# A change to a kernel

A Trainium2 kernel in Tile. Each change is traced through the code before it is run; then its result is given, and at the end why.

## The inputs

The reference program's inputs, by name, type and shape:

~~~text
L0_attn_x: float32 [8, 256, 128]
L0_attn_w_kv_down: float32 [128, 128]
L0_attn_w_kv_up: float32 [128, 2048]
L0_attn_w_q: float32 [128, 1024]
L0_attn_w_out: float32 [1024, 128]
L0_ffn_Wqkv: float32 [6, 128, 3072]
L0_ffn_q_scale: float32 [6, 64]
L0_ffn_k_scale: float32 [6, 64]
L0_ffn_Wo: float32 [6, 1024, 128]
L0_ffn_ln_g: float32 [6, 128]
L0_ffn_ln_b: float32 [6, 128]
L0_ffn_W1: float32 [6, 128, 682]
L0_ffn_b1: float32 [6, 682]
L0_ffn_W2: float32 [6, 341, 128]
L0_ffn_b2: float32 [6, 128]
~~~

## The kernel

This version passes the check below.

~~~python
from contextlib import ExitStack
import numpy as np
import concourse.bass as bass
import concourse.tile as tile
from concourse import mybir
from concourse.masks import make_identity
from concourse._compat import with_exitstack
F32 = mybir.dt.float32
FR = mybir.dt.float32r
BF = mybir.dt.bfloat16
I32 = mybir.dt.int32
AF = mybir.ActivationFunctionType
ALU = mybir.AluOpType
AX = mybir.AxisListType
PSUM = bass.MemoryType.PSUM
P = 128
NB, T, C = 8, 256, 128
H, D = 16, 64
HD = H * D
NL = 6
FF = 341
W = 32
MASKED = -1.0e30
QK_SCALE = 8.0
RSQRT_SEED = 1597463007.0
def _shape_constants():
    f = np.float32
    half = np.arange(0, D, 2, dtype=f)
    inv_freq = (f(1.0) / np.power(f(10000.0), half / f(D))).astype(f)
    t = np.arange(T, dtype=f)
    freqs = (t[:, None] * inv_freq[None, :]).astype(f)
    base = ((half + f(0.4 * D)) / f(1.4 * D)).astype(f)
    power = ((t - f(T // 2)) / f(W // 2)).astype(f)
    scale = np.power(base[None, :], power[:, None]).astype(f)
    inv = (f(1.0) / scale).astype(f)
    cos, sin = np.cos(freqs).astype(f), np.sin(freqs).astype(f)
    rot = np.zeros((T, 2, 2, 2, D // 2), f)
    for i, sc in enumerate((scale * f(QK_SCALE), inv)):
        rot[:, i, 0, 0] = rot[:, i, 0, 1] = cos * sc
        rot[:, i, 1, 0] = sin * sc
        rot[:, i, 1, 1] = -sin * sc
    rot = rot.reshape(2, P, 2, 2 * D).transpose(1, 0, 2, 3).copy()
    q, j = np.arange(P)[:, None] % W, np.arange(W)[None, :]
    own = np.where(j <= q, f(0), f(MASKED)).astype(f)
    prev = np.where(j >= q, f(0), f(MASKED)).astype(f)
    first = prev.copy()
    first[:W] = MASKED
    lm = np.zeros((P, 2, 2, 8, W), f)
    lm[:, 0, 0], lm[:, 1, 0] = first[:, None], prev[:, None]
    lm[:, :, 1] = own[:, None, None]
    causal = np.where(np.arange(P)[None, :] <= np.arange(P)[:, None], f(0), f(MASKED)).astype(f)
    return {"rot": rot, "local_mask": lm.reshape(P, 1024), "causal_mask": np.concatenate([causal, causal], 1)}
@with_exitstack
def kernel_body(
    ctx: ExitStack, tc: tile.TileContext, x, wd, wup, wq, wout,
    wqkv, q_scale, k_scale, wo, ln_g, ln_b, w1, b1, w2, b2,
    rot_c, lmask_c, cmask_c, out,
):
    nc = tc.nc
    V, S, G, TE, SY = nc.vector, nc.scalar, nc.gpsimd, nc.tensor, nc.sync
    const = ctx.enter_context(tc.tile_pool(name="const", bufs=1))
    ident = const.tile([P, P], F32, name="ident")
    make_identity(nc, ident)
    ident_b = const.tile([P, P], BF, name="ident_b")
    V.tensor_copy(ident_b, ident)
    neg_half = const.tile([P, 2], F32, name="neg_half")
    G.memset(neg_half, -0.5)
    lmask = const.tile([P, 2, 512], BF, name="lmask")
    cmask = const.tile([P, 2, P], BF, name="cmask")
    with tc.tile_pool(name="cload", bufs=1) as cl:
        lm_f = cl.tile([P, 1024], F32, name="lm_f")
        SY.dma_start(lm_f, lmask_c)
        V.tensor_copy(lmask.rearrange("p a b -> p (a b)"), lm_f)
        cm_f = cl.tile([P, 256], F32, name="cm_f")
        SY.dma_start(cm_f, cmask_c)
        V.tensor_copy(cmask.rearrange("p a b -> p (a b)"), cm_f)
    xcur = [const.tile([P, 2, C], F32, name=f"xcur{b}") for b in range(NB)]
    resid = [const.tile([P, 2, C], F32, name=f"resid{b}") for b in range(NB)]
    kbd_bufs = [const.tile([P, 8, 2, T], F32, name=f"kbd{i}") for i in range(2)]
    for kb in kbd_bufs:
        G.memset(kb[0:64, :, 1, :], 0.0)
        G.memset(kb[64:128, :, 0, :], 0.0)
    small = ctx.enter_context(tc.tile_pool(name="small", bufs=4))
    xp = ctx.enter_context(tc.tile_pool(name="xp", bufs=2))
    ps_mm = ctx.enter_context(tc.tile_pool(name="ps_mm", bufs=3, space=PSUM))
    ps_tr = ctx.enter_context(tc.tile_pool(name="ps_tr", bufs=2, space=PSUM))
    ps_s = ctx.enter_context(tc.tile_pool(name="ps_s", bufs=1, space=PSUM))
    ps_o = ctx.enter_context(tc.tile_pool(name="ps_o", bufs=1, space=PSUM))
    def split(hi, lo, src, eng=None):
        S.copy(hi, src)
        (eng or V).tensor_tensor(lo, src, hi.bitcast(F32), ALU.subtract)
    def mm3(ps, lh, ll, rh, rl):
        TE.matmul(ps, lh, rh, start=True, stop=False)
        TE.matmul(ps, lh, rl, start=False, stop=False)
        TE.matmul(ps, ll, rh, start=False, stop=True)
    def layer_norm(dst, src):
        st = small.tile([P, 2, 6], F32, name="ln_st")
        mv = small.tile([P, 2, 2], F32, name="ln_mv")
        for t in range(2):
            V.bn_stats(st[:, t, :], src[:, t, :])
            V.bn_aggr(mv[:, t, :], st[:, t, :])
        ve = small.tile([P, 2], F32, name="ln_ve")
        G.tensor_scalar(ve, mv[:, :, 1], 1.0e-5, None, ALU.add)
        rs = small.tile([P, 2], F32, name="ln_rs")
        G.tensor_tensor(rs, ve, neg_half, ALU.pow)
        for t in range(2):
            V.tensor_scalar(dst[:, t, :], src[:, t, :], mv[:, t, 0:1], rs[:, t : t + 1], ALU.subtract, ALU.mult)
    def transposed_split(src, shift):
        ps = ps_tr.tile([P, T], F32, name="xt_ps", tag="tr")
        for t in range(2):
            TE.transpose(ps[:, t * P : (t + 1) * P], src[:, t, :], ident)
        hi = xp.tile([P, T], FR, name="xt_h")
        lo = xp.tile([P, T], FR, name="xt_l")
        if not shift:
            split(hi, lo, ps)
            return hi, lo
        G.memset(hi[64:128, 0:1].bitcast(F32), 0.0)
        G.memset(lo[64:128, 0:1].bitcast(F32), 0.0)
        split(hi[0:64, :], lo[0:64, :], ps[0:64, :])
        split(hi[64:128, 1:T], lo[64:128, 1:T], ps[64:128, 0 : T - 1])
        return hi, lo
    for b in range(NB):
        SY.dma_start(resid[b], x[b].rearrange("(t p) c -> p t c", p=P))
        layer_norm(xcur[b], resid[b])
    with tc.tile_pool(name="wA", bufs=1) as wa, tc.tile_pool(name="stA", bufs=2) as sta, \
            tc.tile_pool(name="actA", bufs=1) as aa, tc.tile_pool(name="pA", bufs=3) as pa:
        def load_split(name, src, n):
            hi = wa.tile([P, n], FR, name=name + "_h")
            lo = wa.tile([P, n], FR, name=name + "_l")
            for c0 in range(0, n, 1024):
                m = min(1024, n - c0)
                st = sta.tile([P, 1024], F32, name="stA_t")
                SY.dma_start(st[:, :m], src[:, c0 : c0 + m])
                split(hi[:, c0 : c0 + m], lo[:, c0 : c0 + m], st[:, :m])
            return hi, lo
        wd_s = load_split("wd", wd, C)
        wq_s = load_split("wq", wq, HD)
        wup_s = load_split("wup", wup, 2 * HD)
        wout_t = wa.tile([P, 8, C], F32, name="wout_t")
        SY.dma_start(wout_t, wout.rearrange("(k p) c -> p k c", p=P))
        for b in range(NB):
            xh, xl = transposed_split(xcur[b], False)
            ps = ps_mm.tile([P, T], F32, name="lat_ps", tag="mm")
            mm3(ps, wd_s[0], wd_s[1], xh, xl)
            lh = pa.tile([P, T], FR, name="lat_h")
            ll = pa.tile([P, T], FR, name="lat_l")
            split(lh, ll, ps)
            kbd = kbd_bufs[b % 2]
            qT = aa.tile([P, 8, T], F32, name="qT_a")
            v = aa.tile([P, 2, H, D], F32, name="v_a")
            for c in range(4):
                ps = ps_mm.tile([P, 2, T], F32, name="qa_ps", tag="mm")
                for i in range(2):
                    cs = slice((2 * c + i) * P, (2 * c + i + 1) * P)
                    mm3(ps[:, i, :], wq_s[0][:, cs], wq_s[1][:, cs], xh, xl)
                S.activation(qT[:, 2 * c : 2 * c + 2, :], ps, AF.Copy, scale=D ** -0.5)
                ps = ps_mm.tile([P, 2, T], F32, name="ka_ps", tag="mm")
                for i in range(2):
                    cs = slice((2 * c + i) * P, (2 * c + i + 1) * P)
                    mm3(ps[:, i, :], wup_s[0][:, cs], wup_s[1][:, cs], lh, ll)
                V.tensor_copy(kbd[0:64, 2 * c : 2 * c + 2, 0, :], ps[0:64])
                S.copy(kbd[64:128, 2 * c : 2 * c + 2, 1, :], ps[64:128])
            for t in range(2):
                for j in range(2):
                    ps = ps_mm.tile([P, 8, D], F32, name="va_ps", tag="mm")
                    cs = slice(HD + j * 512, HD + (j + 1) * 512)
                    ts_ = slice(t * P, (t + 1) * P)
                    mm3(ps, lh[:, ts_], ll[:, ts_], wup_s[0][:, cs], wup_s[1][:, cs])
                    V.tensor_copy(v[:, t, j * 8 : (j + 1) * 8, :], ps)
            yT = aa.tile([P, 8, T], F32, name="yT")
            for hp in range(8):
                sps = ps_s.tile([P, 2, 512], F32, name="sa_ps", tag="s")
                TE.matmul(sps[:, 0, 0:256].rearrange("p (h k) -> p h k", h=2), ident_b, cmask, start=True, stop=False)
                TE.matmul(sps[:, 0, 0:256].rearrange("p (h k) -> p h k", h=2), qT[:, hp, 0:P], kbd[:, hp, :, 0:P], start=False, stop=True)
                TE.matmul(sps[:, 1, :].rearrange("p (h k) -> p h k", h=2), qT[:, hp, P:T], kbd[:, hp, :, :], start=True, stop=False)
                TE.matmul(sps[:, 1, :].rearrange("p (h k) -> p h k", h=2)[:, :, P:T], ident_b, cmask, start=False, stop=True)
                mx = small.tile([P, 2, 2], F32, name="mx_a")
                V.tensor_reduce(mx[:, 0, :], sps[:, 0, 0:256].rearrange("p (h k) -> p h k", h=2), AX.X, ALU.max)
                V.tensor_reduce(mx[:, 1, :], sps[:, 1, :].rearrange("p (h k) -> p h k", h=2), AX.X, ALU.max)
                nm = small.tile([P, 2, 2], F32, name="nm_a")
                V.tensor_scalar(nm, mx, -1.0, None, ALU.mult)
                e = pa.tile([P, 768], F32, name="e_a")
                sm = small.tile([P, 2, 2], F32, name="sm_a")
                ev = [e[:, 0:256].rearrange("p (h k) -> p h k", h=2), e[:, 256:768].rearrange("p (h k) -> p h k", h=2)]
                for t in range(2):
                    n = P * (t + 1)
                    for h in range(2):
                        S.activation(ev[t][:, h, :], sps[:, t, h * n : (h + 1) * n], AF.Exp, bias=nm[:, t, h : h + 1], accum_out=sm[:, t, h : h + 1])
                rs = small.tile([P, 2, 2], F32, name="rs_a")
                V.reciprocal(rs, sm)
                for t in range(2):
                    n = P * (t + 1)
                    G.tensor_tensor(ev[t], ev[t], rs[:, t, :, None].to_broadcast([P, 2, n]), ALU.mult)
                pT = pa.tile([P, 2, 3, P], F32, name="pT_a")
                for h in range(2):
                    tp = ps_tr.tile([P, 3, P], F32, name="pTa_ps", tag="tr")
                    TE.transpose(tp[:, 0, :], ev[0][:, h, :], ident)
                    TE.transpose(tp[:, 1, :], ev[1][:, h, 0:P], ident)
                    TE.transpose(tp[:, 2, :], ev[1][:, h, P:T], ident)
                    (S.copy if h else V.tensor_copy)(pT[:, h], tp)
                yps = ps_o.tile([P, T], F32, name="y_ps", tag="o")
                for h in range(2):
                    TE.matmul(yps[h * 64 : (h + 1) * 64, :], v[:, 0, 2 * hp + h, :], pT[:, h, 0:2, :].rearrange("p a b -> p (a b)"), start=True, stop=False)
                    TE.matmul(yps[h * 64 : (h + 1) * 64, P:T], v[:, 1, 2 * hp + h, :], pT[:, h, 2, :], start=False, stop=True)
                V.tensor_copy(yT[:, hp, :], yps)
            ops = ps_o.tile([P, 2, C], F32, name="oa_ps", tag="o")
            for t in range(2):
                for hp in range(8):
                    TE.matmul(ops[:, t, :], yT[:, hp, t * P : (t + 1) * P], wout_t[:, hp, :], start=hp == 0, stop=hp == 7)
            V.tensor_tensor(resid[b], ops, resid[b], ALU.add)
    wl = ctx.enter_context(tc.tile_pool(name="wl", bufs=1))
    stg = ctx.enter_context(tc.tile_pool(name="stg", bufs=3))
    act = ctx.enter_context(tc.tile_pool(name="act", bufs=2))
    vwp = ctx.enter_context(tc.tile_pool(name="vwp", bufs=3))
    rot = const.tile([P, 2, 2, 2 * D], F32, name="rot")
    SY.dma_start(rot, rot_c)
    def prep(l):
        w = {}
        w["qk_h"] = wl.tile([P, 2048], FR, name="wqk_h")
        w["qk_l"] = wl.tile([P, 2048], FR, name="wqk_l")
        for c0 in range(0, 2048, 1024):
            st = stg.tile([P, 1024], F32, name="stg_t", tag="stg_t")
            SY.dma_start(st, wqkv[l][:, c0 : c0 + 1024])
            split(w["qk_h"][:, c0 : c0 + 1024], w["qk_l"][:, c0 : c0 + 1024], st)
        wv = stg.tile([P, 1024], F32, name="stg_t", tag="stg_t")
        SY.dma_start(wv, wqkv[l][:, 2048:3072])
        wot = stg.tile([P, 8, C], F32, name="wo_t", tag="stg_t")
        SY.dma_start(wot, wo[l].rearrange("(k p) c -> p k c", p=P))
        wvT = stg.tile([P, 8, C], F32, name="wvT", tag="stg_t")
        for i in range(2):
            tp = ps_tr.tile([P, 4, P], F32, name="wv_ps", tag="tr")
            for j in range(4):
                TE.transpose(tp[:, j, :], wv[:, (4 * i + j) * P : (4 * i + j + 1) * P], ident)
            S.copy(wvT[:, 4 * i : 4 * i + 4, :], tp)
        w["v_h"] = wl.tile([P, 4, 512], FR, name="wv_h")
        w["v_l"] = wl.tile([P, 4, 512], FR, name="wv_l")
        for g in range(4):
            ps = ps_mm.tile([P, 4, C], F32, name="wvo_ps", tag="mm")
            for k in range(4):
                h = 4 * k + g
                r = slice((h % 2) * 64, (h % 2) * 64 + 64)
                TE.matmul(ps[:, k, :], wvT[r, h // 2, :], wot[r, h // 2, :], start=True, stop=True)
            pf = ps.rearrange("p k c -> p (k c)")
            split(w["v_h"][:, g, :], w["v_l"][:, g, :], pf)
        gb = wl.tile([P, 2], F32, name="gb")
        SY.dma_start(gb[:, 0:1], ln_g[l].rearrange("(c o) -> c o", o=1))
        SY.dma_start(gb[:, 1:2], ln_b[l].rearrange("(c o) -> c o", o=1))
        w1t = stg.tile([P, 6, P], F32, name="w1_t", tag="stg_t")
        b1t = wl.tile([P, 6], F32, name="b1_t")
        w["w2"] = wl.tile([P, 3, C], F32, name="w2_t")
        G.memset(w1t, 0.0)
        G.memset(b1t, 0.0)
        G.memset(w["w2"][:, 2, :], 0.0)
        for i in range(2):
            SY.dma_start(w1t[:, 3 * i : 3 * i + 2, :], w1[l][:, i * FF : i * FF + 256].rearrange("c (k f) -> c k f", f=P))
            SY.dma_start(w1t[:, 3 * i + 2, 0:85], w1[l][:, i * FF + 256 : (i + 1) * FF])
            SY.dma_start(b1t[:, 3 * i : 3 * i + 2], b1[l][i * FF : i * FF + 256].rearrange("(k f) -> f k", f=P))
            SY.dma_start(b1t[0:85, 3 * i + 2 : 3 * i + 3], b1[l][i * FF + 256 : (i + 1) * FF].rearrange("(f o) -> f o", o=1))
        SY.dma_start(w["w2"][:, 0:2, :], w2[l][0:256].rearrange("(k f) c -> f k c", f=P))
        SY.dma_start(w["w2"][0:85, 2, :], w2[l][256:FF])
        ps = ps_o.tile([P, 6], F32, name="b1_ps", tag="o")
        for k in range(6):
            TE.matmul(ps[:, k : k + 1], w1t[:, k, :], gb[:, 1:2], start=True, stop=True)
        w["b1"] = wl.tile([P, 6], F32, name="b1g")
        V.tensor_tensor(w["b1"], ps, b1t, ALU.add)
        w["w1_h"] = wl.tile([P, 6, P], FR, name="w1_h")
        w["w1_l"] = wl.tile([P, 6, P], FR, name="w1_l")
        V.tensor_scalar(w1t, w1t, gb[:, 0:1], None, ALU.mult)
        split(w["w1_h"], w["w1_l"], w1t)
        w["b2"] = wl.tile([P, C], F32, name="b2_t")
        SY.dma_start(w["b2"], b2[l].rearrange("(o c) -> o c", o=1).to_broadcast([P, C]))
        w["rot"] = wl.tile([P, 2, 2, 2 * D], F32, name="rot_l")
        sc = wl.tile([P, 2, D], F32, name="sc_t")
        SY.dma_start(sc[:, 0, :], q_scale[l].rearrange("(o c) -> o c", o=1).to_broadcast([P, D]))
        SY.dma_start(sc[:, 1, :], k_scale[l].rearrange("(o c) -> o c", o=1).to_broadcast([P, D]))
        for t in range(2):
            for i in range(2):
                V.tensor_tensor(w["rot"][:, t, i, :].rearrange("p (j d) -> p j d", j=2), rot[:, t, i, :].rearrange("p (j d) -> p j d", j=2),
                                sc[:, i, None, :].to_broadcast([P, 2, D]), ALU.mult)
        return w
    def rsqrt(dst, src, n):
        xs = small.tile([P, n], F32, name="rq_x")
        V.tensor_scalar(xs, src, 1.0e-24, None, ALU.max)
        V.tensor_scalar(dst.bitcast(I32), xs.bitcast(I32), -0.5, RSQRT_SEED, ALU.mult, ALU.add)
        nx = small.tile([P, n], F32, name="rq_n")
        V.tensor_scalar(nx, xs, -0.5, None, ALU.mult)
        t = small.tile([P, n], F32, name="rq_t")
        for _ in range(3):
            V.tensor_tensor(t, dst, dst, ALU.mult)
            V.tensor_tensor(t, t, nx, ALU.mult)
            V.scalar_tensor_tensor(dst, t, 1.5, dst, ALU.add, ALU.mult)
    def attention(l, b, w, kbd):
        xh, xl = transposed_split(xcur[b], True)
        x1 = act.tile([P, 2, C], F32, name="x1")
        vw_prev = None
        for t in range(2):
            tok = slice(t * P, (t + 1) * P)
            ss = small.tile([P, 32], F32, name="ss")
            qr = act.tile([P, 2, 8, D], F32, name="qr")
            kr = act.tile([P, 2, 8, D], F32, name="kr", bufs=1)
            for j in range(4):
                ps = ps_mm.tile([P, 8, D], F32, name="qk_ps", tag="mm")
                cs = slice(j * 512, (j + 1) * 512)
                mm3(ps, xh[:, tok], xl[:, tok], w["qk_h"][:, cs], w["qk_l"][:, cs])
                sq = act.tile([P, 8, D], F32, name="sq")
                S.activation(sq, ps, AF.Square)
                V.tensor_reduce(ss[:, j * 8 : (j + 1) * 8], sq, AX.X, ALU.add)
                pr = act.tile([P, 8, 2, 2, 32], F32, name="pr")
                V.tensor_tensor(pr.rearrange("p h j a d -> p h j (a d)"), ps[:, :, None, :].to_broadcast([P, 8, 2, D]),
                                w["rot"][:, t, j // 2, :].rearrange("p (j d) -> p j d", j=2)[:, None].to_broadcast([P, 8, 2, D]), ALU.mult)
                dst = (qr, kr)[j // 2][:, j % 2].rearrange("p h (a d) -> p h a d", a=2)
                for a in range(2):
                    G.tensor_tensor(dst[:, :, a, :], pr[:, :, 0, a, :], pr[:, :, 1, 1 - a, :], ALU.add)
            rn = small.tile([P, 2, 16], F32, name="rn")
            rsqrt(rn.rearrange("p a b -> p (a b)"), ss, 32)
            krf = kr.rearrange("p a h d -> p (a h) d")
            G.tensor_tensor(krf, krf, rn[:, 1, :, None].to_broadcast([P, 16, D]), ALU.mult)
            qT = act.tile([P, 8, P], F32, name="qT")
            for i in range(2):
                tp = ps_tr.tile([P, 4, P], F32, name="qT_ps", tag="tr")
                for k in range(4):
                    TE.transpose(tp[:, k, :], qr[:, i, 2 * k : 2 * k + 2, :].rearrange("p h d -> p (h d)"), ident)
                S.copy(qT[:, 4 * i : 4 * i + 4, :], tp)
                tp = ps_tr.tile([P, 4, P], F32, name="kT_ps", tag="tr")
                for k in range(4):
                    TE.transpose(tp[:, k, :], kr[:, i, 2 * k : 2 * k + 2, :].rearrange("p h d -> p (h d)"), ident)
                S.copy(kbd[0:64, 4 * i : 4 * i + 4, 0, tok], tp[0:64])
                S.copy(kbd[64:128, 4 * i : 4 * i + 4, 1, tok], tp[64:128])
            vw = vwp.tile([P, 4, 4, C], F32, name="vw")
            for g in range(4):
                ps = ps_mm.tile([P, 512], F32, name="v_ps", tag="mm")
                mm3(ps, xh[:, tok], xl[:, tok], w["v_h"][:, g, :], w["v_l"][:, g, :])
                vs = act.tile([P, 512], F32, name="vs")
                S.copy(vs, ps)
                for i in range(4):
                    SY.dma_start(vw[g * 32 : (g + 1) * 32, i, :, :].rearrange("p k c -> p (k c)"), vs[i * 32 : (i + 1) * 32, :])
            sps = ps_s.tile([P, 2, 512], F32, name="s_ps", tag="s")
            for i in range(2):
                TE.matmul(sps[:, i, :], ident_b, lmask[:, t, :], start=True, stop=False)
            sv = sps.rearrange("p i (a h k) -> p i h a k", a=2, h=8)
            for hp in range(8):
                for wi in range(4):
                    r = slice(wi * 32, (wi + 1) * 32)
                    o = sv[r, hp // 4, 2 * (hp % 4) : 2 * (hp % 4) + 2]
                    k0 = t * P + wi * 32
                    last = hp % 4 == 3
                    if k0 == 0:
                        TE.matmul(o[:, :, 1, :], qT[:, hp, r], kbd[:, hp, :, 0:32], start=False, stop=last)
                    else:
                        TE.matmul(o, qT[:, hp, r], kbd[:, hp, :, k0 - 32 : k0 + 32].rearrange("p h (a k) -> p h a k", a=2), start=False, stop=last)
            mx = small.tile([P, 16], F32, name="mx")
            for i in range(2):
                V.tensor_reduce(mx[:, i * 8 : (i + 1) * 8], sv[:, i], AX.XY, ALU.max)
            nb = small.tile([P, 16], F32, name="nb")
            V.scalar_tensor_tensor(nb, mx, -1.0, rn[:, 0, :], ALU.mult, ALU.mult)
            e = act.tile([P, 2, 512], F32, name="e")
            sm = small.tile([P, 2, 8], F32, name="sm")
            e4 = e.rearrange("p i (a h k) -> p i h a k", a=2, h=8)
            for h in range(16):
                S.activation(e4[:, h // 8, h % 8], sv[:, h // 8, h % 8], AF.Exp, scale=rn[:, 0, h : h + 1], bias=nb[:, h : h + 1], accum_out=sm[:, h // 8, h % 8 : h % 8 + 1])
            rs = small.tile([P, 2, 8], F32, name="rs")
            V.reciprocal(rs, sm)
            pT = act.tile([P, 2, 2, 2, P], F32, name="pT")
            for i in range(2):
                ei = e[:, i, :].rearrange("p (a h k) -> p a h k", a=2, h=8)
                G.tensor_tensor(ei, ei, rs[:, i, None, :, None].to_broadcast([P, 2, 8, W]), ALU.mult)
                tp = ps_tr.tile([P, 2, 2, P], F32, name="pT_ps", tag="tr")
                for a in range(2):
                    for hh in range(2):
                        TE.transpose(tp[:, a, hh, :], e[:, i, (2 * a + hh) * P : (2 * a + hh + 1) * P], ident)
                V.tensor_copy(pT[:, i], tp)
            ops = ps_o.tile([P, C], F32, name="o_ps", tag="o")
            for a in (1, 0):
                for k in range(4):
                    for wi in range(4):
                        first = a == 1 and k == 0
                        if a == 0 and t == 0 and wi == 0:
                            continue
                        last = k == 3 and (a == 0 or (t == 0 and wi == 0))
                        r = slice(wi * 32, (wi + 1) * 32)
                        if a == 1:
                            vv = vw[:, wi, k, :]
                        else:
                            vv = vw[:, wi - 1, k, :] if wi else vw_prev[:, 3, k, :]
                        TE.matmul(ops[r, :], pT[:, k // 2, a, k % 2, r], vv, start=first, stop=last)
            vw_prev = vw
            V.tensor_tensor(x1[:, t, :], ops, xcur[b][:, t, :], ALU.add)
        return x1
    def ffn(l, b, w, x1):
        xs = act.tile([P, 2, C], F32, name="xs1")
        G.memset(xs[0:1, 0, 64:C], 0.0)
        SY.dma_start(xs[1:P, :, 64:C], x1[0 : P - 1, :, 64:C])
        SY.dma_start(xs[0:1, 1, 64:C], x1[P - 1 : P, 0, 64:C])
        SY.dma_start(xs[:, :, 0:64], x1[:, :, 0:64])
        xn = act.tile([P, 2, C], F32, name="xn1")
        layer_norm(xn, xs)
        hi, lo = transposed_split(xn, False)
        xb = act.tile([P, 2, C], F32, name="xb")
        G.tensor_tensor(xb, x1, w["b2"][:, None, :].to_broadcast([P, 2, C]), ALU.add)
        gT = act.tile([P, 3, T], F32, name="gT", bufs=1)
        for k in range(3):
            ps = ps_mm.tile([P, 2, T], F32, name="f_ps", tag="mm")
            for i in range(2):
                mm3(ps[:, i, :], w["w1_h"][:, 3 * i + k, :], w["w1_l"][:, 3 * i + k, :], hi, lo)
            ge = act.tile([P, T], F32, name="ge")
            S.activation(ge, ps[:, 1, :], AF.Gelu, bias=w["b1"][:, 3 + k : 4 + k])
            V.scalar_tensor_tensor(gT[:, k, :], ps[:, 0, :], w["b1"][:, k : k + 1], ge, ALU.add, ALU.mult)
        ops = ps_o.tile([P, 2, C], F32, name="f2_ps", tag="o")
        for t in range(2):
            for k in range(3):
                TE.matmul(ops[:, t, :], gT[:, k, t * P : (t + 1) * P], w["w2"][:, k, :], start=k == 0, stop=k == 2)
        if l < NL - 1:
            V.tensor_tensor(xcur[b], ops, xb, ALU.add)
        else:
            G.tensor_tensor(xb, xb, resid[b], ALU.add)
            V.tensor_tensor(xb, ops, xb, ALU.add)
            SY.dma_start(out[b].rearrange("(t p) c -> p t c", p=P), xb)
    for l in range(NL):
        w = prep(l)
        for b in range(NB):
            x1 = attention(l, b, w, kbd_bufs[b % 2])
            ffn(l, b, w, x1)
_INS = ['L0_attn_x', 'L0_attn_w_kv_down', 'L0_attn_w_kv_up', 'L0_attn_w_q', 'L0_attn_w_out', 'L0_ffn_Wqkv',
        'L0_ffn_q_scale', 'L0_ffn_k_scale', 'L0_ffn_Wo', 'L0_ffn_ln_g', 'L0_ffn_ln_b', 'L0_ffn_W1', 'L0_ffn_b1',
        'L0_ffn_W2', 'L0_ffn_b2']
def kernel(**inputs):
    import concourse.bacc as bacc
    from concourse.bass_utils import run_bass_kernel_spmd
    nc = bacc.Bacc("TRN2", target_bir_lowering=False, num_devices=1)
    arrays, args = {}, []
    named = [(n, np.ascontiguousarray(inputs[n])) for n in _INS] + list(_shape_constants().items())
    for name, a in named:
        arrays[f"in_{name}_dram"] = a
        args.append(nc.dram_tensor(f"in_{name}_dram", a.shape, mybir.dt.from_np(a.dtype), kind="ExternalInput").ap())
    args.append(nc.dram_tensor("out_0_dram", (NB, T, C), F32, kind="ExternalOutput").ap())
    with tile.TileContext(nc) as tc:
        kernel_body(tc, *args)
    r = run_bass_kernel_spmd(nc, [arrays], core_ids=[0])
    return r.results[0]["out_0_dram"]
~~~

## The check

Each version is built for the chip and then run in the instruction-level simulator with its race detector on. The run must end, and the outputs must be finite and agree with the reference within bounds. A version can fail by a data race, a semaphore race, a deadlock, NaN or inf, wrong values, a read of memory that it has not written, or a refusal by the build. The simulator fills memory that was never written with NaN and refuses most reads of bytes that still belong to an earlier tile. Tile gives a tile its slot at its first write; tiles of one tag take their slots in the order in which the code first writes them, while other ready work may be reordered; a deadlock over slots is found when the kernel is built.

## Change 1, to the kernel above

~~~diff
--- before.py
+++ after.py
@@ -21,6 +21,7 @@
 FF = 341
 W = 32
 MASKED = -1.0e30
+KRB = 1
 QK_SCALE = 8.0
 RSQRT_SEED = 1597463007.0
 def _shape_constants():
@@ -75,17 +76,19 @@
         SY.dma_start(cm_f, cmask_c)
         V.tensor_copy(cmask.rearrange("p a b -> p (a b)"), cm_f)
     xcur = [const.tile([P, 2, C], F32, name=f"xcur{b}") for b in range(NB)]
-    resid = [const.tile([P, 2, C], F32, name=f"resid{b}") for b in range(NB)]
+    dram = ctx.enter_context(tc.tile_pool(name="dram", bufs=1, space=bass.MemoryType.DRAM))
+    resid = [dram.tile([P, 2, C], F32, name=f"resid{b}") for b in range(NB)]
     kbd_bufs = [const.tile([P, 8, 2, T], F32, name=f"kbd{i}") for i in range(2)]
     for kb in kbd_bufs:
         G.memset(kb[0:64, :, 1, :], 0.0)
         G.memset(kb[64:128, :, 0, :], 0.0)
     small = ctx.enter_context(tc.tile_pool(name="small", bufs=4))
     xp = ctx.enter_context(tc.tile_pool(name="xp", bufs=2))
-    ps_mm = ctx.enter_context(tc.tile_pool(name="ps_mm", bufs=3, space=PSUM))
+    ps_mm = ctx.enter_context(tc.tile_pool(name="ps_mm", bufs=2, space=PSUM))
     ps_tr = ctx.enter_context(tc.tile_pool(name="ps_tr", bufs=2, space=PSUM))
-    ps_s = ctx.enter_context(tc.tile_pool(name="ps_s", bufs=1, space=PSUM))
+    ps_s = ctx.enter_context(tc.tile_pool(name="ps_s", bufs=2, space=PSUM))
     ps_o = ctx.enter_context(tc.tile_pool(name="ps_o", bufs=1, space=PSUM))
+    ps_f = ctx.enter_context(tc.tile_pool(name="ps_f", bufs=1, space=PSUM))
     def split(hi, lo, src, eng=None):
         S.copy(hi, src)
         (eng or V).tensor_tensor(lo, src, hi.bitcast(F32), ALU.subtract)
@@ -105,12 +108,12 @@
         G.tensor_tensor(rs, ve, neg_half, ALU.pow)
         for t in range(2):
             V.tensor_scalar(dst[:, t, :], src[:, t, :], mv[:, t, 0:1], rs[:, t : t + 1], ALU.subtract, ALU.mult)
-    def transposed_split(src, shift):
+    def transposed_split(src, shift, tag):
         ps = ps_tr.tile([P, T], F32, name="xt_ps", tag="tr")
         for t in range(2):
             TE.transpose(ps[:, t * P : (t + 1) * P], src[:, t, :], ident)
-        hi = xp.tile([P, T], FR, name="xt_h")
-        lo = xp.tile([P, T], FR, name="xt_l")
+        hi = xp.tile([P, T], FR, name="xt_h", tag="xt_h" + tag)
+        lo = xp.tile([P, T], FR, name="xt_l", tag="xt_l" + tag)
         if not shift:
             split(hi, lo, ps)
             return hi, lo
@@ -120,8 +123,9 @@
         split(hi[64:128, 1:T], lo[64:128, 1:T], ps[64:128, 0 : T - 1])
         return hi, lo
     for b in range(NB):
-        SY.dma_start(resid[b], x[b].rearrange("(t p) c -> p t c", p=P))
-        layer_norm(xcur[b], resid[b])
+        x_in = xp.tile([P, 2, C], F32, name="x_in", tag="x_in")
+        SY.dma_start(x_in, x[b].rearrange("(t p) c -> p t c", p=P))
+        layer_norm(xcur[b], x_in)
     with tc.tile_pool(name="wA", bufs=1) as wa, tc.tile_pool(name="stA", bufs=2) as sta, \
             tc.tile_pool(name="actA", bufs=1) as aa, tc.tile_pool(name="pA", bufs=3) as pa:
         def load_split(name, src, n):
@@ -139,7 +143,7 @@
         wout_t = wa.tile([P, 8, C], F32, name="wout_t")
         SY.dma_start(wout_t, wout.rearrange("(k p) c -> p k c", p=P))
         for b in range(NB):
-            xh, xl = transposed_split(xcur[b], False)
+            xh, xl = transposed_split(xcur[b], False, "f")
             ps = ps_mm.tile([P, T], F32, name="lat_ps", tag="mm")
             mm3(ps, wd_s[0], wd_s[1], xh, xl)
             lh = pa.tile([P, T], FR, name="lat_h")
@@ -169,14 +173,14 @@
                     V.tensor_copy(v[:, t, j * 8 : (j + 1) * 8, :], ps)
             yT = aa.tile([P, 8, T], F32, name="yT")
             for hp in range(8):
-                sps = ps_s.tile([P, 2, 512], F32, name="sa_ps", tag="s")
-                TE.matmul(sps[:, 0, 0:256].rearrange("p (h k) -> p h k", h=2), ident_b, cmask, start=True, stop=False)
-                TE.matmul(sps[:, 0, 0:256].rearrange("p (h k) -> p h k", h=2), qT[:, hp, 0:P], kbd[:, hp, :, 0:P], start=False, stop=True)
-                TE.matmul(sps[:, 1, :].rearrange("p (h k) -> p h k", h=2), qT[:, hp, P:T], kbd[:, hp, :, :], start=True, stop=False)
-                TE.matmul(sps[:, 1, :].rearrange("p (h k) -> p h k", h=2)[:, :, P:T], ident_b, cmask, start=False, stop=True)
+                sps = [ps_s.tile([P, 512], F32, name="sa_ps", tag="s") for _ in range(2)]
+                TE.matmul(sps[0][:, 0:256].rearrange("p (h k) -> p h k", h=2), ident_b, cmask, start=True, stop=False)
+                TE.matmul(sps[0][:, 0:256].rearrange("p (h k) -> p h k", h=2), qT[:, hp, 0:P], kbd[:, hp, :, 0:P], start=False, stop=True)
+                TE.matmul(sps[1].rearrange("p (h k) -> p h k", h=2), qT[:, hp, P:T], kbd[:, hp, :, :], start=True, stop=False)
+                TE.matmul(sps[1].rearrange("p (h k) -> p h k", h=2)[:, :, P:T], ident_b, cmask, start=False, stop=True)
                 mx = small.tile([P, 2, 2], F32, name="mx_a")
-                V.tensor_reduce(mx[:, 0, :], sps[:, 0, 0:256].rearrange("p (h k) -> p h k", h=2), AX.X, ALU.max)
-                V.tensor_reduce(mx[:, 1, :], sps[:, 1, :].rearrange("p (h k) -> p h k", h=2), AX.X, ALU.max)
+                V.tensor_reduce(mx[:, 0, :], sps[0][:, 0:256].rearrange("p (h k) -> p h k", h=2), AX.X, ALU.max)
+                V.tensor_reduce(mx[:, 1, :], sps[1].rearrange("p (h k) -> p h k", h=2), AX.X, ALU.max)
                 nm = small.tile([P, 2, 2], F32, name="nm_a")
                 V.tensor_scalar(nm, mx, -1.0, None, ALU.mult)
                 e = pa.tile([P, 768], F32, name="e_a")
@@ -185,7 +189,7 @@
                 for t in range(2):
                     n = P * (t + 1)
                     for h in range(2):
-                        S.activation(ev[t][:, h, :], sps[:, t, h * n : (h + 1) * n], AF.Exp, bias=nm[:, t, h : h + 1], accum_out=sm[:, t, h : h + 1])
+                        S.activation(ev[t][:, h, :], sps[t][:, h * n : (h + 1) * n], AF.Exp, bias=nm[:, t, h : h + 1], accum_out=sm[:, t, h : h + 1])
                 rs = small.tile([P, 2, 2], F32, name="rs_a")
                 V.reciprocal(rs, sm)
                 for t in range(2):
@@ -198,7 +202,7 @@
                     TE.transpose(tp[:, 1, :], ev[1][:, h, 0:P], ident)
                     TE.transpose(tp[:, 2, :], ev[1][:, h, P:T], ident)
                     (S.copy if h else V.tensor_copy)(pT[:, h], tp)
-                yps = ps_o.tile([P, T], F32, name="y_ps", tag="o")
+                yps = ps_f.tile([P, T], F32, name="y_ps", tag="f")
                 for h in range(2):
                     TE.matmul(yps[h * 64 : (h + 1) * 64, :], v[:, 0, 2 * hp + h, :], pT[:, h, 0:2, :].rearrange("p a b -> p (a b)"), start=True, stop=False)
                     TE.matmul(yps[h * 64 : (h + 1) * 64, P:T], v[:, 1, 2 * hp + h, :], pT[:, h, 2, :], start=False, stop=True)
@@ -207,7 +211,10 @@
             for t in range(2):
                 for hp in range(8):
                     TE.matmul(ops[:, t, :], yT[:, hp, t * P : (t + 1) * P], wout_t[:, hp, :], start=hp == 0, stop=hp == 7)
-            V.tensor_tensor(resid[b], ops, resid[b], ALU.add)
+            x_in = xp.tile([P, 2, C], F32, name="x_in2", tag="x_in")
+            SY.dma_start(x_in, x[b].rearrange("(t p) c -> p t c", p=P))
+            V.tensor_tensor(x_in, ops, x_in, ALU.add)
+            SY.dma_start(resid[b], x_in)
     wl = ctx.enter_context(tc.tile_pool(name="wl", bufs=1))
     stg = ctx.enter_context(tc.tile_pool(name="stg", bufs=3))
     act = ctx.enter_context(tc.tile_pool(name="act", bufs=2))
@@ -289,137 +296,174 @@
             V.tensor_tensor(t, dst, dst, ALU.mult)
             V.tensor_tensor(t, t, nx, ALU.mult)
             V.scalar_tensor_tensor(dst, t, 1.5, dst, ALU.add, ALU.mult)
-    def attention(l, b, w, kbd):
-        xh, xl = transposed_split(xcur[b], True)
-        x1 = act.tile([P, 2, C], F32, name="x1")
-        vw_prev = None
-        for t in range(2):
-            tok = slice(t * P, (t + 1) * P)
-            ss = small.tile([P, 32], F32, name="ss")
-            qr = act.tile([P, 2, 8, D], F32, name="qr")
-            kr = act.tile([P, 2, 8, D], F32, name="kr", bufs=1)
-            for j in range(4):
-                ps = ps_mm.tile([P, 8, D], F32, name="qk_ps", tag="mm")
-                cs = slice(j * 512, (j + 1) * 512)
-                mm3(ps, xh[:, tok], xl[:, tok], w["qk_h"][:, cs], w["qk_l"][:, cs])
-                sq = act.tile([P, 8, D], F32, name="sq")
-                S.activation(sq, ps, AF.Square)
-                V.tensor_reduce(ss[:, j * 8 : (j + 1) * 8], sq, AX.X, ALU.add)
-                pr = act.tile([P, 8, 2, 2, 32], F32, name="pr")
-                V.tensor_tensor(pr.rearrange("p h j a d -> p h j (a d)"), ps[:, :, None, :].to_broadcast([P, 8, 2, D]),
-                                w["rot"][:, t, j // 2, :].rearrange("p (j d) -> p j d", j=2)[:, None].to_broadcast([P, 8, 2, D]), ALU.mult)
-                dst = (qr, kr)[j // 2][:, j % 2].rearrange("p h (a d) -> p h a d", a=2)
-                for a in range(2):
-                    G.tensor_tensor(dst[:, :, a, :], pr[:, :, 0, a, :], pr[:, :, 1, 1 - a, :], ALU.add)
-            rn = small.tile([P, 2, 16], F32, name="rn")
-            rsqrt(rn.rearrange("p a b -> p (a b)"), ss, 32)
-            krf = kr.rearrange("p a h d -> p (a h) d")
-            G.tensor_tensor(krf, krf, rn[:, 1, :, None].to_broadcast([P, 16, D]), ALU.mult)
-            qT = act.tile([P, 8, P], F32, name="qT")
-            for i in range(2):
-                tp = ps_tr.tile([P, 4, P], F32, name="qT_ps", tag="tr")
-                for k in range(4):
-                    TE.transpose(tp[:, k, :], qr[:, i, 2 * k : 2 * k + 2, :].rearrange("p h d -> p (h d)"), ident)
-                S.copy(qT[:, 4 * i : 4 * i + 4, :], tp)
-                tp = ps_tr.tile([P, 4, P], F32, name="kT_ps", tag="tr")
-                for k in range(4):
-                    TE.transpose(tp[:, k, :], kr[:, i, 2 * k : 2 * k + 2, :].rearrange("p h d -> p (h d)"), ident)
-                S.copy(kbd[0:64, 4 * i : 4 * i + 4, 0, tok], tp[0:64])
-                S.copy(kbd[64:128, 4 * i : 4 * i + 4, 1, tok], tp[64:128])
-            vw = vwp.tile([P, 4, 4, C], F32, name="vw")
-            for g in range(4):
-                ps = ps_mm.tile([P, 512], F32, name="v_ps", tag="mm")
-                mm3(ps, xh[:, tok], xl[:, tok], w["v_h"][:, g, :], w["v_l"][:, g, :])
-                vs = act.tile([P, 512], F32, name="vs")
-                S.copy(vs, ps)
-                for i in range(4):
-                    SY.dma_start(vw[g * 32 : (g + 1) * 32, i, :, :].rearrange("p k c -> p (k c)"), vs[i * 32 : (i + 1) * 32, :])
-            sps = ps_s.tile([P, 2, 512], F32, name="s_ps", tag="s")
-            for i in range(2):
-                TE.matmul(sps[:, i, :], ident_b, lmask[:, t, :], start=True, stop=False)
-            sv = sps.rearrange("p i (a h k) -> p i h a k", a=2, h=8)
-            for hp in range(8):
+    class Unit:
+        pass
+    def stage_a(u):
+        l, b, t, w = u.l, u.b, u.t, u.w
+        if t == 0:
+            u.xt = transposed_split(xcur[b], True, "a")
+        else:
+            u.xt = u.prev.xt
+        xh, xl = u.xt
+        tok = slice(t * P, (t + 1) * P)
+        ss = small.tile([P, 32], F32, name="ss")
+        u.qr = act.tile([P, 2, 8, D], F32, name="qr")
+        u.kr = act.tile([P, 2, 8, D], F32, name="kr", bufs=KRB)
+        for j in (2, 3, 0, 1):
+            ps = ps_mm.tile([P, 8, D], F32, name="qk_ps", tag="mm")
+            cs = slice(j * 512, (j + 1) * 512)
+            mm3(ps, xh[:, tok], xl[:, tok], w["qk_h"][:, cs], w["qk_l"][:, cs])
+            sq = act.tile([P, 8, D], F32, name="sq")
+            S.activation(sq, ps, AF.Square)
+            pr = act.tile([P, 8, 2, 2, 32], F32, name="pr")
+            V.tensor_tensor(pr.rearrange("p h j a d -> p h j (a d)"), ps[:, :, None, :].to_broadcast([P, 8, 2, D]),
+                            w["rot"][:, t, j // 2, :].rearrange("p (j d) -> p j d", j=2)[:, None].to_broadcast([P, 8, 2, D]), ALU.mult)
+            V.tensor_reduce(ss[:, j * 8 : (j + 1) * 8], sq, AX.X, ALU.add)
+            dst = (u.qr, u.kr)[j // 2][:, j % 2].rearrange("p h (a d) -> p h a d", a=2)
+            for a in range(2):
+                G.tensor_tensor(dst[:, :, a, :], pr[:, :, 0, a, :], pr[:, :, 1, 1 - a, :], ALU.add)
+        u.rn = small.tile([P, 2, 16], F32, name="rn")
+        rsqrt(u.rn.rearrange("p a b -> p (a b)"), ss, 32)
+        for i, x_ in ((1, u.kr), (0, u.qr)):
+            xf = x_.rearrange("p a h d -> p (a h) d")
+            G.tensor_tensor(xf, xf, u.rn[:, i, :, None].to_broadcast([P, 16, D]), ALU.mult)
+        u.vw = vwp.tile([P, 4, 4, C], F32, name="vw")
+        for g in range(4):
+            ps = ps_mm.tile([P, 512], F32, name="v_ps", tag="mm")
+            mm3(ps, xh[:, tok], xl[:, tok], w["v_h"][:, g, :], w["v_l"][:, g, :])
+            vs = act.tile([P, 512], F32, name="vs")
+            S.copy(vs, ps)
+            for i in range(4):
+                SY.dma_start(u.vw[g * 32 : (g + 1) * 32, i, :, :].rearrange("p k c -> p (k c)"), vs[i * 32 : (i + 1) * 32, :])
+    def stage_b(u):
+        l, b, t, w = u.l, u.b, u.t, u.w
+        kbd = kbd_bufs[b % 2]
+        tok = slice(t * P, (t + 1) * P)
+        qT = act.tile([P, 8, P], F32, name="qT")
+        u.e = act.tile([P, 2, 512], F32, name="e")
+        for i in range(2):
+            tp = ps_tr.tile([P, 4, P], F32, name="kT_ps", tag="tr")
+            for k in range(4):
+                TE.transpose(tp[:, k, :], u.kr[:, i, 2 * k : 2 * k + 2, :].rearrange("p h d -> p (h d)"), ident)
+            S.copy(kbd[0:64, 4 * i : 4 * i + 4, 0, tok], tp[0:64])
+            S.copy(kbd[64:128, 4 * i : 4 * i + 4, 1, tok], tp[64:128])
+            tp = ps_tr.tile([P, 4, P], F32, name="qT_ps", tag="tr")
+            for k in range(4):
+                TE.transpose(tp[:, k, :], u.qr[:, i, 2 * k : 2 * k + 2, :].rearrange("p h d -> p (h d)"), ident)
+            S.copy(qT[:, 4 * i : 4 * i + 4, :], tp)
+            sps = ps_s.tile([P, 512], F32, name="s_ps", tag="s")
+            TE.matmul(sps, ident_b, lmask[:, t, :], start=True, stop=False)
+            sv = sps.rearrange("p (a h k) -> p h a k", a=2, h=8)
+            for hq in range(4):
+                hp = 4 * i + hq
                 for wi in range(4):
                     r = slice(wi * 32, (wi + 1) * 32)
-                    o = sv[r, hp // 4, 2 * (hp % 4) : 2 * (hp % 4) + 2]
+                    o = sv[r, 2 * hq : 2 * hq + 2]
                     k0 = t * P + wi * 32
-                    last = hp % 4 == 3
+                    last = hq == 3
                     if k0 == 0:
                         TE.matmul(o[:, :, 1, :], qT[:, hp, r], kbd[:, hp, :, 0:32], start=False, stop=last)
                     else:
                         TE.matmul(o, qT[:, hp, r], kbd[:, hp, :, k0 - 32 : k0 + 32].rearrange("p h (a k) -> p h a k", a=2), start=False, stop=last)
-            mx = small.tile([P, 16], F32, name="mx")
-            for i in range(2):
-                V.tensor_reduce(mx[:, i * 8 : (i + 1) * 8], sv[:, i], AX.XY, ALU.max)
-            nb = small.tile([P, 16], F32, name="nb")
-            V.scalar_tensor_tensor(nb, mx, -1.0, rn[:, 0, :], ALU.mult, ALU.mult)
-            e = act.tile([P, 2, 512], F32, name="e")
-            sm = small.tile([P, 2, 8], F32, name="sm")
-            e4 = e.rearrange("p i (a h k) -> p i h a k", a=2, h=8)
-            for h in range(16):
-                S.activation(e4[:, h // 8, h % 8], sv[:, h // 8, h % 8], AF.Exp, scale=rn[:, 0, h : h + 1], bias=nb[:, h : h + 1], accum_out=sm[:, h // 8, h % 8 : h % 8 + 1])
-            rs = small.tile([P, 2, 8], F32, name="rs")
+            nb = small.tile([P, 8], F32, name="nb")
+            V.tensor_reduce(nb, sv, AX.XY, ALU.max, negate=True)
+            sm = small.tile([P, 8], F32, name="sm")
+            ei = u.e[:, i, :]
+            e4 = ei.rearrange("p (a h k) -> p h a k", a=2, h=8)
+            for h in range(8):
+                S.activation(e4[:, h], sv[:, h], AF.Exp, bias=nb[:, h : h + 1], accum_out=sm[:, h : h + 1])
+            rs = small.tile([P, 8], F32, name="rs")
             V.reciprocal(rs, sm)
-            pT = act.tile([P, 2, 2, 2, P], F32, name="pT")
-            for i in range(2):
-                ei = e[:, i, :].rearrange("p (a h k) -> p a h k", a=2, h=8)
-                G.tensor_tensor(ei, ei, rs[:, i, None, :, None].to_broadcast([P, 2, 8, W]), ALU.mult)
-                tp = ps_tr.tile([P, 2, 2, P], F32, name="pT_ps", tag="tr")
-                for a in range(2):
-                    for hh in range(2):
-                        TE.transpose(tp[:, a, hh, :], e[:, i, (2 * a + hh) * P : (2 * a + hh + 1) * P], ident)
-                V.tensor_copy(pT[:, i], tp)
-            ops = ps_o.tile([P, C], F32, name="o_ps", tag="o")
-            for a in (1, 0):
-                for k in range(4):
-                    for wi in range(4):
-                        first = a == 1 and k == 0
-                        if a == 0 and t == 0 and wi == 0:
-                            continue
-                        last = k == 3 and (a == 0 or (t == 0 and wi == 0))
-                        r = slice(wi * 32, (wi + 1) * 32)
-                        if a == 1:
-                            vv = vw[:, wi, k, :]
-                        else:
-                            vv = vw[:, wi - 1, k, :] if wi else vw_prev[:, 3, k, :]
-                        TE.matmul(ops[r, :], pT[:, k // 2, a, k % 2, r], vv, start=first, stop=last)
-            vw_prev = vw
-            V.tensor_tensor(x1[:, t, :], ops, xcur[b][:, t, :], ALU.add)
-        return x1
-    def ffn(l, b, w, x1):
+            ea = ei.rearrange("p (a h k) -> p a h k", a=2, h=8)
+            G.tensor_tensor(ea, ea, rs[:, None, :, None].to_broadcast([P, 2, 8, W]), ALU.mult)
+    def stage_c(u):
+        l, b, t, w = u.l, u.b, u.t, u.w
+        pT = act.tile([P, 2, 2, 2, P], F32, name="pT")
+        for i in range(2):
+            tp = ps_tr.tile([P, 2, 2, P], F32, name="pT_ps", tag="tr")
+            for a in range(2):
+                for hh in range(2):
+                    TE.transpose(tp[:, a, hh, :], u.e[:, i, (2 * a + hh) * P : (2 * a + hh + 1) * P], ident)
+            V.tensor_copy(pT[:, i], tp)
+        ops = ps_o.tile([P, C], F32, name="o_ps", tag="o")
+        for a in (1, 0):
+            for k in range(4):
+                for wi in range(4):
+                    first = a == 1 and k == 0
+                    if a == 0 and t == 0 and wi == 0:
+                        continue
+                    last = k == 3 and (a == 0 or (t == 0 and wi == 0))
+                    r = slice(wi * 32, (wi + 1) * 32)
+                    if a == 1:
+                        vv = u.vw[:, wi, k, :]
+                    else:
+                        vv = u.vw[:, wi - 1, k, :] if wi else u.prev.vw[:, 3, k, :]
+                    TE.matmul(ops[r, :], pT[:, k // 2, a, k % 2, r], vv, start=first, stop=last)
+        if t == 0:
+            u.x1 = act.tile([P, 2, C], F32, name="x1")
+        else:
+            u.x1 = u.prev.x1
+        V.tensor_tensor(u.x1[:, t, :], ops, xcur[b][:, t, :], ALU.add)
+    def stage_f1(u):
+        x1, w = u.x1, u.w
         xs = act.tile([P, 2, C], F32, name="xs1")
         G.memset(xs[0:1, 0, 64:C], 0.0)
         SY.dma_start(xs[1:P, :, 64:C], x1[0 : P - 1, :, 64:C])
         SY.dma_start(xs[0:1, 1, 64:C], x1[P - 1 : P, 0, 64:C])
         SY.dma_start(xs[:, :, 0:64], x1[:, :, 0:64])
-        xn = act.tile([P, 2, C], F32, name="xn1")
-        layer_norm(xn, xs)
-        hi, lo = transposed_split(xn, False)
-        xb = act.tile([P, 2, C], F32, name="xb")
-        G.tensor_tensor(xb, x1, w["b2"][:, None, :].to_broadcast([P, 2, C]), ALU.add)
+        u.xn = act.tile([P, 2, C], F32, name="xn1")
+        layer_norm(u.xn, xs)
+        u.xb = act.tile([P, 2, C], F32, name="xb")
+        G.tensor_tensor(u.xb, x1, w["b2"][:, None, :].to_broadcast([P, 2, C]), ALU.add)
+        if u.l == NL - 1:
+            r = xp.tile([P, 2, C], F32, name="r_in", tag="x_in")
+            SY.dma_start(r, resid[u.b])
+            G.tensor_tensor(u.xb, u.xb, r, ALU.add)
+    def stage_f2(u):
+        l, b, w, xb = u.l, u.b, u.w, u.xb
+        hi, lo = transposed_split(u.xn, False, "f")
         gT = act.tile([P, 3, T], F32, name="gT", bufs=1)
         for k in range(3):
-            ps = ps_mm.tile([P, 2, T], F32, name="f_ps", tag="mm")
+            ps = ps_f.tile([P, 2, T], F32, name="f_ps", tag="f")
             for i in range(2):
                 mm3(ps[:, i, :], w["w1_h"][:, 3 * i + k, :], w["w1_l"][:, 3 * i + k, :], hi, lo)
             ge = act.tile([P, T], F32, name="ge")
             S.activation(ge, ps[:, 1, :], AF.Gelu, bias=w["b1"][:, 3 + k : 4 + k])
             V.scalar_tensor_tensor(gT[:, k, :], ps[:, 0, :], w["b1"][:, k : k + 1], ge, ALU.add, ALU.mult)
-        ops = ps_o.tile([P, 2, C], F32, name="f2_ps", tag="o")
+        ops = ps_f.tile([P, 2, C], F32, name="f2_ps", tag="f")
         for t in range(2):
             for k in range(3):
                 TE.matmul(ops[:, t, :], gT[:, k, t * P : (t + 1) * P], w["w2"][:, k, :], start=k == 0, stop=k == 2)
         if l < NL - 1:
             V.tensor_tensor(xcur[b], ops, xb, ALU.add)
         else:
-            G.tensor_tensor(xb, xb, resid[b], ALU.add)
             V.tensor_tensor(xb, ops, xb, ALU.add)
             SY.dma_start(out[b].rearrange("(t p) c -> p t c", p=P), xb)
-    for l in range(NL):
-        w = prep(l)
-        for b in range(NB):
-            x1 = attention(l, b, w, kbd_bufs[b % 2])
-            ffn(l, b, w, x1)
+    units = []
+    n = NL * NB * 2
+    lag_b, lag_c, lag_f1, lag_f2 = 1, 2, 3, 4
+    for s in range(n + lag_f2):
+        def at(lag):
+            return units[s - lag] if 0 <= s - lag < n else None
+        if s < n:
+            u = Unit()
+            u.l, u.b, u.t = s // (2 * NB), s // 2 % NB, s % 2
+            if s % (2 * NB) == 0:
+                u.w = prep(u.l)
+            else:
+                u.w = units[-1].w
+            u.prev = units[-1] if u.t else None
+            units.append(u)
+        if at(lag_c):
+            stage_c(at(lag_c))
+        if at(lag_f2) and at(lag_f2).t:
+            stage_f2(at(lag_f2))
+        if at(lag_f1) and at(lag_f1).t:
+            stage_f1(at(lag_f1))
+        if at(lag_b):
+            stage_b(at(lag_b))
+        if s < n:
+            stage_a(units[s])
 _INS = ['L0_attn_x', 'L0_attn_w_kv_down', 'L0_attn_w_kv_up', 'L0_attn_w_q', 'L0_attn_w_out', 'L0_ffn_Wqkv',
         'L0_ffn_q_scale', 'L0_ffn_k_scale', 'L0_ffn_Wo', 'L0_ffn_ln_g', 'L0_ffn_ln_b', 'L0_ffn_W1', 'L0_ffn_b1',
         'L0_ffn_W2', 'L0_ffn_b2']
~~~

### Trace

1. Hunks in order.
 - `KRB = 1` is a constant, the buffer count of `kr`.
 - `resid` becomes DRAM tiles; `ps_mm` goes from 3 to 2 buffers, `ps_s` from 1 to 2, and `ps_f` is new.
 - `transposed_split` takes a tag, giving `xt_ha`/`xt_la` and `xt_hf`/`xt_lf`.
 - The input norm loads `x_in` (pool `xp`) in place of `resid`.
 - Phase A: `sps` becomes two one-bank tiles, `y_ps` moves to tag "f", and the residual re-reads `x` and stores to DRAM.
 - `attention` and `ffn` become `stage_a`, `stage_b`, `stage_c`, `stage_f1`, `stage_f2` over 96 units with lags 0, 1, 2, 3, 4. q is normalised before the transpose and `negate=True` is used on the max.
 - The driver calls `prep(u.l)` at each `s % 16 == 0`, before the lagged stages of that step.

2. PSUM. Before: 3 + 2 + one two-bank tile + 1 = 8 banks. After: mm 2, tr 2, s 2 (`[P, 512]` F32 is 2 KiB, one bank), o 1, f 1, again 8. `f_ps` `[P, 2, T]` is 2 KiB, one bank. It fits.

3. SBUF. `resid` leaves: 8 × 1 KiB freed. Added: two more xt tags × 2 buffers × 1 KiB = 4 KiB, and `x_in` 2 KiB. Net growth is negative, so no space question remains.

4. `resid` in DRAM. Phase A writes it with `SY.dma_start(resid[b], x_in)`; the first read is `SY.dma_start(r, resid[u.b])` in `stage_f1` for l = 5. Written whole before it is read, and Tile tracks the tile. `V.tensor_tensor(x_in, ops, x_in, ALU.add)` has one PSUM input, legal for the Vector engine. `x_in2` shares tag `x_in` with 2 buffers, each use short.

5. Phase A scores. Both `sa_ps` tiles of one `hp` take the two "s" slots and are released after the Exps; the next `hp` follows. Each bank has its own start matmul, and the second bank's mask matmul with `start=False` adds onto columns already set. Closed.

6. Is `kr` with one buffer a trap? At step s the order is `stage_b(s-1)`, then `stage_a(s)`. `kr` of s-1 is last read by the kT transposes of `stage_b(s-1)`, traced before the first write of the next `kr`. No later reader exists, so one slot suffices.

7. `vw`, 3 buffers. At step s, `stage_a(s)` takes the slot of s-3. Its last reader is `u.prev.vw[:, 3, k, :]` in `stage_c(s-2)`, traced earlier in the same step. Closed. `e` (2): `stage_b(s-1)` takes the slot of s-3, finished in step s-1's `stage_c`. `qr` (2): the same kind of margin.

8. Numerics. q is multiplied by `rn[:, 0]` before the transpose, so the masked scores need no scale; `nb` is the negated max and Exp adds it. This equals the former `scale`/`bias` form, with masked terms going to zero. `xcur[b]` is overwritten in `stage_f2(s-4)`; the next layer's `stage_a` of that batch comes later: unit 15's f2 is at step 19, batch 7's next `stage_a` at step 30; batch 0's f2 (unit 1) is at step 5. Both data paths hold.

9. `xs1` reads: `stage_f1` runs for t = 1 units only, and `u.x1` is then shared with `u.prev`, both halves written by `stage_c` of t = 0 and t = 1. Unit 1: c at step 3, f1 at step 4. Closed.

10. The driver and the layer weights. `wl` has `bufs=1`. Step 0: `prep(0)` has no predecessor. Steps 1 to 15 read the layer 0 tiles. Step 16: `prep(1)` is traced first, then `stage_c(14)`, no f2 (unit 12 has t = 0), `stage_f1(13)`, `stage_b(15)`, `stage_a(16)`. Step 17: `stage_c(15)`, `stage_f2(13)`. Step 18: `stage_f1(15)`. Step 19: `stage_f2(15)`. So layer 0's `b1g`, `w1_h`, `w1_l`, `w2_t` and `b2_t` are still to be read after `prep(1)` is traced.

11. Does that by itself lock? `w["qk_h"]`, `w["v_h"]` and `rot_l` of layer 0 are last read in `stage_a`, by unit 15 at step 15. Their slots come free. For `w2_t` and the others, the scheduler may let the new write wait while later-traced ready work runs, so a late reader alone is not a cycle. The question is whether a waiting `prep(1)` instruction holds something the late readers need.

12. The resource held is tag "o", one buffer. In `prep`: `ps = ps_o.tile([P, 6], F32, name="b1_ps", tag="o")`, six matmuls into it, then `V.tensor_tensor(w["b1"], ps, b1t, ALU.add)`. The inputs `gb`, `w1t`, `b1t` are available: `gb` and `b1_t` of layer 0 were read only within `prep(0)`. So `b1_ps` can be filled. Its release requires the add. The add is the first write of layer 1's `b1g`, whose single slot belongs to layer 0's `b1g` until its last reader, `S.activation(ge, ps[:, 1, :], AF.Gelu, bias=w["b1"][:, 3 + k : 4 + k])` and the following `scalar_tensor_tensor` in `stage_f2(15)`.

13. Does `stage_f2(15)` need tag "o"? It reads `u.xn`, made in `stage_f1(15)` from `x1`, whose halves are written by `V.tensor_tensor(u.x1[:, t, :], ops, xcur[b][:, t, :], ALU.add)` in `stage_c(14)` and `stage_c(15)`. There `ops = ps_o.tile([P, C], F32, name="o_ps", tag="o")`. These two tiles come after `b1_ps` in the code, so they are first written after it, in the one slot that `b1_ps` holds.

14. The cycle: `o_ps` of unit 14 waits for `b1_ps` to be released; `b1_ps` waits for the add into the new `b1g`; the new `b1g` waits for `stage_f2(15)`; that waits for `x1` from `o_ps` of units 14 and 15. Could reordering escape? Letting `o_ps` go ahead of `b1_ps` would break the first-write order inside one tag, which is fixed. The old code ran `prep(l + 1)` after the last `ffn` of layer l, so no reader was outstanding.

15. A second, looser hold: `w1t` keeps one of three `stg_t` slots until the split into the new `w1_h`, also waiting on `stage_f2(15)`. No late stage uses `stg_t`, so this adds no cycle of its own.

16. Weighing. The slots, banks and lags of the unit pipeline itself hold. The fault is at the layer boundary, independent of timing: with a single "o" slot and a single `b1g` slot the wait closes on itself at the first change of layer, step 16. The build's slot allocation should report it before anything runs, so the forecast is a deadlock.

Verdict before the run: it deadlocks (chance of passing: 4 in 100).

### Result

The version deadlocked.

~~~text
DeadlockException: Deadlock detected!
Tile w2_t_8097 (needed by I-8100, InstMemset from kernel.py::260) is waiting for a slot of tag 'w2_t' (without tag= or offset=, a tile's tag is its name) of pool 'wl' (bufs=1); all of that tag's slots are held by w2_t_3800.
Tile b1_t_12708 (needed by I-12711, InstMemset from kernel.py::259) is waiting for a slot of tag 'b1_t' (without tag= or offset=, a tile's tag is its name) of pool 'wl' (bufs=1); all of that tag's slots are held by b1_t_8096.
Tile b2_t_8125 (needed by I-8126, InstDMACopy from kernel.py::278) is waiting for a slot of tag 'b2_t' (without tag= or offset=, a tile's tag is its name) of pool 'wl' (bufs=1); all of that tag's slots are held by b2_t_3828.
Tile r_in_28911 (needed by I-28912, InstDMACopy from kernel.py::420) is waiting for a slot of tag 'x_in' of pool 'xp' (bufs=2); all of that tag's slots are held by r_in_27775, r_in_28343.
Tile xs1_9871 (needed by I-9872, InstMemset from kernel.py::410) is waiting for a slot of tag 'xs1' (without tag= or offset=, a tile's tag is its name) of pool 'act' (bufs=2); all of that tag's slots are held by xs1_8743, xs1_9307.
Tile o_ps_8148 (needed by I-8149, InstMatmult from kernel.py::401) is waiting for a slot of tag 'o' of pool 'ps_o' (bufs=1); all of that tag's slots are held by b1_ps_8111.
Tile b1g_8118 (needed by I-8119, InstTensorTensor from kernel.py::272) is waiting for a slot of tag 'b1g' (without tag= or offset=, a tile's tag is its name) of pool 'wl' (bufs=1); all of that tag's slots are held by b1g_3821.
Tile w1_h_8120 (needed by I-8123, InstTensorCopy from kernel.py::93) is waiting for a slot of tag 'w1_h' (without tag= or offset=, a tile's tag is its name) of pool 'wl' (bufs=1); all of that tag's slots are held by w1_h_3823.
[cut]
~~~

## Trying a fix

Steps 12 to 14 found this fault. The message's `o_ps_8148` waits for `b1_ps_8111`, and `b1g_8118` waits for `b1g_3821`, which `stage_f2(15)` still reads. A second `b1g` slot lets the add release "o"; the other printed weight waits then resolve.

~~~diff
--- before.py
+++ after.py
@@ -269,5 +269,5 @@
         for k in range(6):
             TE.matmul(ps[:, k : k + 1], w1t[:, k, :], gb[:, 1:2], start=True, stop=True)
-        w["b1"] = wl.tile([P, 6], F32, name="b1g")
+        w["b1"] = wl.tile([P, 6], F32, name="b1g", bufs=2)
         V.tensor_tensor(w["b1"], ps, b1t, ALU.add)
         w["w1_h"] = wl.tile([P, 6, P], FR, name="w1_h")
~~~

The add can now write the new `b1g` while layer 0's is still read, so `b1_ps` leaves tag "o" and units 14 and 15 can finish. The waiting `w1_h`, `w1_l`, `w2_t` and `b2_t` hold only a `stg_t` slot, which no late stage needs. The cost is one padded small tile per partition. The main risk is a fault hidden behind this one, or space that counts tighter than about 203 KiB. Chance of passing: 86 in 100.

The patched version passed the check.

The run confirms that a second `b1g` slot cures the fault for the check: the add no longer waits for `stage_f2(15)`, so tag "o" comes free. The space suffices; the count behind the figure of about 203 KiB is not printed. Nothing of the change is given up beyond one small tile of SBUF. Moving `b1_ps` to tag "mm" is another likely place, untested. The patched version was not run on a chip.

## Why change 1 failed

The deciding rule is stated with the check: tiles of one tag are first written in code order, so a single-slot tag passes on only when its holder's last use is done. The original kernel was protected because `ffn` of the last batch preceded the next `prep`, which left no reader of the old layer's weights outstanding.

On a chip. The build stops while the instructions are being ordered, so no program exists and nothing reaches a chip.

The trace in hindsight. The forecast of a deadlock was right, and steps 12 to 14 decided it. The wait on the new `w1_h`, noted in step 15, is also printed. It remains in the patched version, which passes, so it closed no cycle of its own. That version keeps the lines weighed in steps 2 to 9, which settles the doubts there as far as the simulator goes.

To carry over. When a loop is software-pipelined under Tile, check each per-layer load against the lagged stages still to come: if it holds the last slot of a tag those stages need while waiting for a slot that frees only when they have read the old weight, the build deadlocks.
